# A change to a kernel

A Trainium2 kernel in Tile for eight cores. Each change is traced through the code before it is run; then its result is given, and at the end why.

## The inputs

From the reference program:

~~~python
kernel_name = 'mk_perceiver_d1_seqx_r4_5b818a'
~~~

The reference program's inputs, by name, type and shape, before any split over the cores:

~~~text
x: bfloat16 [2, 256, 256]
ctx_1024: bfloat16 [2, 4096, 256]
L0_xattn_w_q: bfloat16 [256, 1024]
L0_xattn_w_k: bfloat16 [256, 1024]
L0_xattn_w_v: bfloat16 [256, 1024]
L0_xattn_w_o: bfloat16 [1024, 256]
L0_attn_wq: bfloat16 [256, 256]
L0_attn_wk: bfloat16 [256, 256]
L0_attn_wv: bfloat16 [256, 256]
L0_attn_wo: bfloat16 [256, 256]
L0_ffn_Wg: bfloat16 [256, 8]
L0_ffn_bg: bfloat16 [8]
L0_ffn_W1: bfloat16 [8, 256, 256]
L0_ffn_b1: bfloat16 [8, 256]
L0_ffn_W2: bfloat16 [8, 256, 256]
L0_ffn_b2: bfloat16 [8, 256]
~~~

## The kernel

This version passes the check below.

~~~python
import numpy as np
import ml_dtypes
import concourse.bass as bass
import concourse.tile as tile
from concourse import mybir
BF = mybir.dt.bfloat16
F32 = mybir.dt.float32
AF = mybir.ActivationFunctionType
ALU = mybir.AluOpType
AX = mybir.AxisListType
ENG = mybir.EngineType
GROUPS = [list(range(8))]
EPS = 1e-5
BIG = 2.0**100
def input_shard_spec():
    return {}
def kernel(tc, ins, outs):
    nc = tc.nc
    x, ctx = ins["x"], ins["ctx_1024"]
    out = outs[0]
    with (
        tc.sbuf_pool(name="const", bufs=1) as cp,
        tc.sbuf_pool(name="big", bufs=1) as bp,
        tc.sbuf_pool(name="work", bufs=2) as wp,
        tc.sbuf_pool(name="probs", bufs=7) as prp,
    ):
        xs = cp.tile([128, 4, 256], BF, name="xs")
        xt = x[:, :, :].rearrange("b (t p) d -> p (b t) d", p=128)
        ctxT = bp.tile([128, 2, 8192], BF, name="ctxT")
        def load_ctx(c):
            nc.sync.dma_start_transpose(
                out=ctxT[:, :, c * 512 : (c + 1) * 512],
                in_=ctx[c // 8, (c % 8) * 512 : (c % 8 + 1) * 512, :],
            )
        ident_d = nc.inline_tensor(np.eye(128, dtype=ml_dtypes.bfloat16))
        ident = cp.tile([128, 128], BF, name="ident")
        wq = cp.tile([128, 2, 128], BF, name="wq")
        wk = cp.tile([128, 2, 128], BF, name="wk")
        wv = cp.tile([128, 2, 128], BF, name="wv")
        nc.scalar.dma_start(out=ident[:], in_=ident_d[:, :])
        nc.sync.dma_start(out=xs[:, 0:2, :], in_=xt[:, 0:2, :])
        load_ctx(0)
        pid = nc.scalar.partition_id()
        for w_t, w_d in ((wk, "L0_xattn_w_k"), (wv, "L0_xattn_w_v"), (wq, "L0_xattn_w_q")):
            nc.scalar.dma_start(
                out=w_t[:],
                in_=ins[w_d][:, bass.ds(pid * 128, 128)].rearrange("(t p) n -> p t n", p=128),
            )
        load_ctx(1)
        nc.sync.dma_start(out=xs[:, 2:4, :], in_=xt[:, 2:4, :])
        load_ctx(2)
        load_ctx(3)
        x_own = cp.tile([128, 256], BF, name="x_own")
        xv = x[:, :, :].rearrange("b (t q) d -> (b t) q d", q=128)
        wn = bp.tile([128, 3, 2, 256], BF, name="wn")
        for i, n in enumerate(("L0_attn_wq", "L0_attn_wk", "L0_attn_wv")):
            nc.sync.dma_start(out=wn[:, i], in_=ins[n][:, :].rearrange("(t p) d -> p t d", p=128))
        for c in range(4, 16):
            load_ctx(c)
        spid = nc.sync.partition_id()
        for h in range(2):
            for s in range(4):
                nc.sync.dma_start(
                    out=x_own[h * 64 + s * 16 : h * 64 + (s + 1) * 16, :], in_=xv[s, bass.ds(spid * 16, 16), :]
                )
        woT = bp.tile([128, 2, 256], BF, name="woT")
        nc.sync.dma_start_transpose(out=woT[:], in_=ins["L0_attn_wo"][:, :])
        wo1 = bp.tile([128, 8, 256], BF, name="wo1")
        w1 = bp.tile([128, 16, 256], BF, name="w1")
        w2 = bp.tile([128, 16, 256], BF, name="w2")
        maskb = bp.tile([16, 8, 256], BF, name="maskb")
        b2 = bp.tile([8, 256], BF, name="b2")
        mask_np = np.zeros((16, 8, 256), dtype=ml_dtypes.bfloat16)
        sel_np = np.zeros((16, 8), dtype=ml_dtypes.bfloat16)
        for e in range(8):
            mask_np[e, e, :] = -BIG
            mask_np[8 + e, e + 1 :, :] = -BIG
            sel_np[8 + e, e] = 1.0
            sel_np[8 + e, e + 1 :] = -1.0
        mask_d = nc.inline_tensor(mask_np)
        sel_d = nc.inline_tensor(sel_np)
        sel = cp.tile([16, 8], BF, name="sel")
        half_np = np.zeros((128, 8), dtype=np.float32)
        half_np[:64, 0:5] = (1.0, 1.0, 0.0, 0.0, 1.0)
        half_np[64:, 0:5] = (-4.0, 4.0, 2.0, 2.0, 0.0)
        half_d = nc.inline_tensor(half_np)
        hc = cp.tile([128, 8], F32, name="hc")
        wg = cp.tile([128, 2, 8], BF, name="wg")
        bg = cp.tile([1, 8], BF, name="bg")
        ones1 = cp.tile([1, 64], BF, name="ones1")
        nc.gpsimd.memset(ones1[:], 1.0)
        def late_loads():
            nc.sync.dma_start(out=wo1[:], in_=ins["L0_xattn_w_o"][:, :].rearrange("(r p) n -> p r n", p=128))
            nc.sync.dma_start(out=hc[:], in_=half_d[:, :])
            nc.sync.dma_start(out=wg[:], in_=ins["L0_ffn_Wg"][:, :].rearrange("(t p) e -> p t e", p=128))
            nc.sync.dma_start(out=bg[:], in_=ins["L0_ffn_bg"][:].rearrange("(o e) -> o e", o=1))
            nc.sync.dma_start(out=w1[:], in_=ins["L0_ffn_W1"][:, :, :].rearrange("e (t p) i -> p (e t) i", p=128))
            nc.sync.dma_start(out=w2[:], in_=ins["L0_ffn_W2"][:, :, :].rearrange("e (t p) i -> p (e t) i", p=128))
            nc.sync.dma_start(out=maskb[:], in_=mask_d[:])
            nc.sync.dma_start(out=sel[:], in_=sel_d[:, :])
            nc.sync.dma_start(out=b2[:], in_=ins["L0_ffn_b2"][:, :])
            for e in range(8):
                nc.sync.dma_start(out=maskb[8 + e : 9 + e, e, :], in_=ins["L0_ffn_b1"][e : e + 1, :])
        zero = cp.tile([128, 512], BF, name="zero")
        nc.vector.memset(zero[:], 0.0)
        pw = cp.tile([128, 4], F32, name="pw")
        nc.vector.memset(pw[:], -0.5)
        neg1 = cp.tile([128, 1], F32, name="neg1")
        nc.vector.memset(neg1[:], -1.0)
        eps_t = cp.tile([128, 1], F32, name="eps_t")
        nc.vector.memset(eps_t[:], EPS)
        va = bp.tile([128, 64, 2, 65], BF, name="va")
        nc.gpsimd.memset(va[:, :, :, 64:65], 1.0)
        oT = cp.tile([128, 8, 4, 16], BF, name="oT")
        wqkvT = bp.tile([128, 2, 768], BF, name="wqkvT")
        xc = cp.tile([128, 256], F32, name="xc")
        with (
            tc.psum_pool(name="acc", bufs=1) as accp,
            tc.psum_pool(name="ps", bufs=2) as pp,
        ):
            qT = cp.tile([128, 512], BF, name="qT")
            kT = bp.tile([128, 8192], BF, name="kT")
            xnT = cp.tile([128, 4, 2, 128], BF, name="xnT")
            xn = cp.tile([128, 4, 256], BF, name="xn")
            def warm(count, cols, tag):
                t = accp.tile([128, 512], F32, name="warm", tag=tag)
                for _ in range(count):
                    nc.tensor.matmul(t[:, :cols], zero[:, 0:128], zero[:, :cols], start=True, stop=True)
            rstd0 = cp.tile([128, 2, 2], F32, name="rstd0")
            mv0 = cp.tile([128, 4, 2], F32, name="mv0")
            def stats(b):
                st = wp.tile([128, 2, 6], F32, name="st")
                mv, rs = mv0[:, 2 * b : 2 * b + 2], rstd0[:, b]
                for t in range(2):
                    nc.vector.bn_stats(st[:, t, :], xs[:, 2 * b + t, :])
                for t in range(2):
                    nc.vector.bn_aggr(mv[:, t, :], st[:, t, :])
                nc.gpsimd.tensor_scalar(rs.rearrange("p (t o) -> p t o", o=1), mv[:, :, 1:2], EPS, None, ALU.add)
                nc.gpsimd.tensor_tensor(rs, rs, pw[:, 0:2], ALU.pow)
            def normalise(b):
                for t in range(2):
                    n = 2 * b + t
                    nc.vector.tensor_scalar(
                        xn[:, n, :], xs[:, n, :], mv0[:, n, 0:1], rstd0[:, b, t : t + 1], ALU.subtract, ALU.mult
                    )
            def turn_x(b):
                tp = accp.tile([128, 4, 128], BF, name="tp", tag="acc1")
                for t in range(2):
                    for d in range(2):
                        nc.tensor.transpose(tp[:, 2 * t + d, :], xn[:, 2 * b + t, d * 128 : (d + 1) * 128], ident[:])
                nc.vector.tensor_copy(xnT[:, 2 * b : 2 * b + 2, :, :], tp[:].rearrange("p (t d) n -> p t d n", t=2))
            def queries(b):
                qp = accp.tile([128, 256], F32, name="qp", tag="acc1")
                for d in range(2):
                    nc.tensor.matmul(qp[:], wq[:, d, :], xnT[:, 2 * b : 2 * b + 2, d, :], start=d == 0, stop=d == 1)
                nc.vector.tensor_copy(qT[:, b * 256 : (b + 1) * 256], qp[:])
            def proj_k(c, copy):
                kp = accp.tile([128, 512], F32, name="kp", tag="kp")
                sl = slice(c * 512, (c + 1) * 512)
                for d in range(2):
                    nc.tensor.matmul(kp[:], wk[:, d, :], ctxT[:, d, sl], start=d == 0, stop=d == 1)
                copy(kT[:, sl], kp[:])
            def proj_v(c, tag="vp"):
                vp = accp.tile([128, 4, 128], F32, name="vp", tag=tag)
                for t in range(4):
                    for d in range(2):
                        nc.tensor.matmul(
                            vp[:, t, :],
                            ctxT[:, d, c * 512 + t * 128 : c * 512 + (t + 1) * 128],
                            wv[:, d, :],
                            start=d == 0,
                            stop=d == 1,
                        )
                nc.vector.tensor_copy(
                    va[:, c * 4 : (c + 1) * 4, :, 0:64], vp[:].rearrange("p t (h e) -> p t h e", h=2)
                )
            def scores(i):
                b = i // 16
                sc = pp.tile([128, 2, 2, 256], F32, name="sc", tag="sc")
                for t in range(2):
                    k0 = (2 * i + t) * 128
                    for h in range(2):
                        nc.tensor.matmul(
                            sc[:, h, t, :],
                            kT[64 * h : 64 * h + 64, k0 : k0 + 128],
                            qT[64 * h : 64 * h + 64, b * 256 : (b + 1) * 256],
                            start=True,
                            stop=True,
                        )
                pr = prp.tile([128, 2, 2, 256], BF, name="pr")
                nc.scalar.activation(pr[:], sc[:], AF.Exp, scale=0.125)
                return pr
            acc = {}
            def attend(i, pr):
                b = i // 16
                if i % 16 == 0:
                    acc[b] = accp.tile([128, 2, 2, 65], F32, name="o_ps", tag=f"acc{b}")
                for t in range(2):
                    kt = 2 * i + t
                    for qt in range(2):
                        for h in range(2):
                            nc.tensor.matmul(
                                acc[b][:, qt, h, :],
                                pr[:, h, t, qt * 128 : (qt + 1) * 128],
                                va[:, kt, h, :],
                                start=(kt % 32 == 0 and qt == 0 and h == 0),
                                stop=kt % 32 == 31,
                                skip_group_check=True,
                            )
            on = [cp.tile([128, 2, 2, 64], BF, name=f"on{b}") for b in range(2)]
            def divide(b):
                rl = wp.tile([128, 2, 2, 1], F32, name="rl")
                nc.vector.reciprocal(rl[:], acc[b][:, :, :, 64:65])
                nc.vector.tensor_tensor(on[b][:], acc[b][:, :, :, 0:64], rl[:].to_broadcast([128, 2, 2, 64]), ALU.mult)
            def turn(b):
                ot = accp.tile([128, 2, 128], BF, name="ot", tag="vp" if b == 0 else "acc0")
                for t in range(2):
                    nc.tensor.transpose(ot[:, t, :], on[b][:, t, :, :], ident[:])
                nc.vector.tensor_copy(
                    oT[:, :, 2 * b : 2 * b + 2, :].rearrange("p s t q -> p t s q"),
                    ot[:].rearrange("p t (s q) -> p t s q", s=8),
                )
            wc = bp.tile([128, 3, 2, 256], BF, name="wc")
            scratch = nc.dram_tensor("wc_rows", [768, 256], BF)
            def fold_sum(src, name):
                p, n, w = src.shape
                buf = bp.tile([p, n, w // 2], F32, name=name)
                w //= 2
                nc.gpsimd.tensor_tensor(buf[:], src[:, :, :w], src[:, :, w:], ALU.add)
                while w > 1:
                    w //= 2
                    nc.gpsimd.tensor_tensor(buf[:, :, :w], buf[:, :, :w], buf[:, :, w : 2 * w], ALU.add)
                return buf[:, :, 0:1]
            def centre():
                mean = wp.tile([128, 6, 1], F32, name="wmean")
                flat = wn[:].rearrange("p i t d -> p (i t) d")
                total = fold_sum(flat, "wfold")
                nc.gpsimd.tensor_scalar(mean[:], total, -1.0 / 256.0, None, ALU.mult)
                nc.gpsimd.tensor_tensor(
                    wc[:].rearrange("p i t d -> p (i t) d"), flat, mean[:].to_broadcast([128, 6, 256]), ALU.add
                )
                nc.gpsimd.dma_start(out=scratch[:, :].rearrange("(i p) d -> p i d", p=128), in_=wc[:].rearrange("p i t d -> p (i t) d"))
                nc.sync.dma_start_transpose(out=wqkvT[:, :, 0:512], in_=scratch[0:512, :])
                nc.sync.dma_start_transpose(out=wqkvT[:, :, 512:768], in_=scratch[512:768, :])
                mx = wp.tile([128, 1], F32, name="xmean")
                total = fold_sum(x_own[:].rearrange("p (n d) -> p n d", n=1), "xfold")
                nc.gpsimd.tensor_scalar(mx[:].rearrange("p (n d) -> p n d", n=1), total, -1.0 / 256.0, None, ALU.mult)
                nc.gpsimd.tensor_scalar(xc[:], x_own[:], mx[:], None, ALU.add)
            with tc.manual_schedule(engines={ENG.PE, ENG.Activation, ENG.DVE, ENG.Pool, ENG.SP}):
                tiny = cp.tile([128, 1], F32, name="tiny")
                nc.scalar.activation(tiny[:], eps_t[:], AF.Exp)
                warm(9, 512, "acc1")
                stats(0)
                normalise(0)
                proj_k(0, nc.scalar.copy)
                turn_x(0)
                proj_v(0)
                queries(0)
                probs = {}
                def attend_chunk(c):
                    attend(2 * c, probs.pop(2 * c))
                    attend(2 * c + 1, probs.pop(2 * c + 1))
                v_next, a_next = 1, 0
                for c in range(16):
                    if c + 1 < 16:
                        proj_k(c + 1, nc.scalar.copy if c == 0 else nc.vector.tensor_copy)
                    for i in (2 * c, 2 * c + 1):
                        probs[i] = scores(i)
                    if v_next <= (c + 1 if c < 5 else c if c < 11 else c - 1):
                        proj_v(v_next)
                        v_next += 1
                    if c == 15:
                        proj_v(15, "kp")
                    if a_next <= (c - 1 if c < 8 else c - 2):
                        attend_chunk(a_next)
                        a_next += 1
                        if a_next == 8:
                            divide(0)
                        if a_next == 9:
                            turn(0)
                    if c == 0:
                        stats(1)
                    if c == 1:
                        normalise(1)
                        centre()
                        late_loads()
                    if c == 2:
                        turn_x(1)
                    if c == 3:
                        queries(1)
                nc.scalar.activation(tiny[:], eps_t[:], AF.Sqrt)
                attend_chunk(14)
                attend_chunk(15)
                divide(1)
                turn(1)
                warm(5, 512, "kp")
        g1 = cp.tile([128, 8, 64], BF, name="g1")
        with tc.collective(replica_groups=GROUPS, shared_outs=[g1[:]], sems=1) as cc:
            inc = cc.remote_dma_broadcast_einops(
                g1[:], oT[:].rearrange("p s t q -> p s (t q)"), remote_sem=cc.sems[0], rearrange="R p S f -> S p R f"
            )
            cc.wait_inc(cc.sems[0], inc, acquire=[g1[:]])
        with (
            tc.psum_pool(name="unit", bufs=4) as up,
            tc.psum_pool(name="misc", bufs=3) as mp,
            tc.psum_pool(name="idle", bufs=1) as ip,
        ):
            def warm(count, cols):
                t = ip.tile([128, 512], F32, name="warm2")
                for _ in range(count):
                    nc.tensor.matmul(t[:, :cols], zero[:, 0:128], zero[:, :cols], start=True, stop=True)
            def transpose_64(src, name, copy):
                ps = mp.tile([128, 2, 64], BF, name=name + "_ps", tag="m")
                for d in range(2):
                    nc.tensor.transpose(ps[:, d, :], src[:, d * 128 : (d + 1) * 128], ident[0:64, 0:64])
                t = wp.tile([128, 2, 64], BF, name=name)
                copy(t[:], ps[:])
                return t
            def inv_std(src, rows, name):
                st = wp.tile([rows, 6], F32, name=name + "_st")
                mv = wp.tile([rows, 2], F32, name=name + "_mv")
                r = wp.tile([rows, 1], F32, name=name)
                nc.vector.bn_stats(st[:], src)
                nc.vector.bn_aggr(mv[:], st[:])
                nc.scalar.activation(r[:], mv[:, 1:2], AF.Sqrt, bias=eps_t[:rows, :])
                nc.vector.reciprocal(r[:], r[:])
                return r, mv
            with tc.manual_schedule(engines={ENG.PE, ENG.Activation, ENG.DVE}):
                x1p = mp.tile([128, 256], F32, name="x1p", tag="m")
                for r in range(8):
                    for h in range(2):
                        nc.tensor.matmul(
                            x1p[64 * h : 64 * h + 64, :],
                            g1[:, r, :],
                            wo1[:, r, :],
                            start=r == 0,
                            stop=r == 7,
                            skip_group_check=True,
                        )
                x1c = cp.tile([128, 256], BF, name="x1c")
                nc.vector.tensor_tensor(x1c[:], x1p[:], xc[:], ALU.add)
                warm(2, 256)
                x1T = transpose_64(x1c[0:64, :], "x1T", nc.scalar.copy)
                warm(2, 256)
                rstd, mv1 = inv_std(x1c[:], 128, "rstd")
                qk = mp.tile([128, 256], F32, name="qk", tag="m")
                for d in range(2):
                    for h in range(2):
                        nc.tensor.matmul(
                            qk[64 * h : 64 * h + 64, :],
                            x1T[:, d, :],
                            wqkvT[:, d, h * 256 : (h + 1) * 256],
                            start=d == 0,
                            stop=d == 1,
                            skip_group_check=True,
                        )
                vp = mp.tile([64, 256], F32, name="vp", tag="m")
                for d in range(2):
                    nc.tensor.matmul(vp[:], x1T[:, d, :], wqkvT[:, d, 512:768], start=d == 0, stop=d == 1)
                warm(6, 512)
                sq = wp.tile([128, 256], F32, name="sq")
                nc.scalar.activation(sq[:], qk[:], AF.Square)
                rs0 = wp.tile([128, 2], F32, name="rs0")
                nc.vector.tensor_tensor(rs0[:, 0:1], rstd[:], hc[:, 0:1], ALU.mult)
                nc.vector.tensor_tensor(rs0[:, 1:2], rstd[:], rstd[:], ALU.mult)
                nrm = wp.tile([128, 16], F32, name="nrm")
                nc.vector.tensor_reduce(nrm[:], sq[:].rearrange("p (h e) -> p h e", e=16), AX.X, ALU.add)
                vn = cp.tile([64, 8, 2, 17], BF, name="vn")
                nc.gpsimd.memset(vn[:, :, :, 16:17], 1.0)
                nc.scalar.mul(vn[:, :, :, 0:16], vp[:].rearrange("p (s j e) -> p s j e", s=8, j=2), rstd[0:64, :])
                beta = wp.tile([128, 16], F32, name="beta")
                coef = wp.tile([128, 16], F32, name="coef")
                nc.vector.tensor_scalar(beta[:], nrm[:], rs0[:, 1:2], -1.0, ALU.mult, ALU.add)
                nc.vector.reciprocal(beta[:], beta[:])
                nc.vector.tensor_scalar(coef[:], beta[:], rs0[:, 0:1], None, ALU.mult)
                aug = cp.tile([128, 4, 8, 16], BF, name="aug")
                nc.gpsimd.memset(aug[:], 0.0)
                bview = beta[:].rearrange("p (s j o) -> p j s o", j=2, o=1)
                nc.gpsimd.tensor_scalar(aug[:, 1::2, :, 0:1], bview, hc[:, 1:2], hc[:, 2:3], ALU.mult, ALU.add)
                nc.scalar.activation(aug[:, 1::2, :, 1:2], bview, AF.Identity, bias=hc[:, 4:5], scale=hc[:, 3:4])
                for j in range(2):
                    nc.vector.tensor_tensor(
                        aug[:, 2 * j, :, :],
                        qk[:].rearrange("p (s j e) -> p j s e", s=8, j=2)[:, j],
                        coef[:].rearrange("p (s j o) -> p j s o", j=2, o=1)[:, j].to_broadcast([128, 8, 16]),
                        ALU.mult,
                    )
                at = mp.tile([128, 4, 128], BF, name="at", tag="m")
                for g in (1, 3, 0, 2):
                    nc.tensor.transpose(at[:, g, :], aug[:, g, :, :], ident[:])
                warm(7, 512)
                augT = cp.tile([128, 4, 128], BF, name="augT")
                nc.vector.tensor_copy(augT[:], at[:])
                x1 = cp.tile([128, 256], F32, name="x1")
                nc.vector.tensor_tensor(x1[:], x1p[:], x_own[:], ALU.add)
            d2 = cp.tile([64, 8, 128], BF, name="d2")
            v2 = cp.tile([128, 4, 34], BF, name="v2")
            with tc.collective(replica_groups=GROUPS, shared_outs=[d2[:], v2[:]], sems=2) as cc:
                inc0 = cc.remote_dma_broadcast_einops(
                    v2[:],
                    vn[:].rearrange("p s j e -> p s (j e)"),
                    remote_sem=cc.sems[0],
                    rearrange="R (s p) S e -> S (R p) s e",
                    sizes={"p": 16},
                )
                inc1 = cc.remote_dma_broadcast_einops(
                    d2[:], augT[:], remote_sem=cc.sems[1], rearrange="R (S p) g e -> S (g p) R e", sizes={"p": 16}
                )
                cc.wait_inc(cc.sems[0], inc0, acquire=[v2[:]])
                cc.wait_inc(cc.sems[1], inc1, acquire=[d2[:]])
            with tc.manual_schedule(engines={ENG.PE, ENG.Activation, ENG.DVE}):
                d2v = d2[:].rearrange("p r (c b t q) -> p c b t r q", c=2, b=2, t=2)
                k2 = [cp.tile([64, 2, 8, 16], BF, name=f"k2_{b}") for b in range(2)]
                nc.vector.tensor_copy(k2[0][:], d2v[:, 1, 0])
                nc.gpsimd.tensor_copy(k2[1][:], d2v[:, 1, 1])
                us, rr, ss, wgt = [], [], [], []
                for n in range(4):
                    b, j = n // 2, n % 2
                    u = up.tile([128, 2, 256], F32, name="u", tag="u")
                    for t in range(2):
                        nc.tensor.matmul(
                            u[:, t, :],
                            k2[b][32 * j : 32 * j + 32, t, :, :],
                            d2v[32 * j : 32 * j + 32, 0, b],
                            start=True,
                            stop=True,
                        )
                    us.append(u[:].rearrange("p t q -> p (t q)"))
                    rr.append(bp.tile([128, 512], F32, name=f"cm{n}"))
                    ss.append(bp.tile([128, 512], F32, name=f"rt{n}"))
                    wgt.append(bp.tile([128, 2, 2, 128], BF, name=f"wgt{n}"))
                warm(15, 512)
                def cosh_v(n):
                    nc.vector.tensor_scalar(rr[n][:], us[n], 1.0, 1.0, ALU.add, ALU.max)
                def square_a(n):
                    nc.scalar.activation(ss[n][:], rr[n][:], AF.Square)
                def root_c(n):
                    nc.scalar.activation(ss[n][:], ss[n][:], AF.Sqrt, bias=neg1[:])
                def weight_p(n):
                    nc.gpsimd.tensor_tensor(
                        wgt[n][:].rearrange("p t a q -> p (t a q)"), rr[n][:], ss[n][:], ALU.subtract
                    )
                def clamp_a(n):
                    nc.scalar.activation(rr[n][:], us[n], AF.Relu)
                def square_v(n):
                    nc.vector.scalar_tensor_tensor(ss[n][:], rr[n][:], 2.0, rr[n][:], ALU.add, ALU.mult)
                def root_u(n):
                    nc.scalar.activation(ss[n][:], ss[n][:], AF.Sqrt)
                def weight_v(n):
                    nc.vector.scalar_tensor_tensor(
                        wgt[n][:].rearrange("p t a q -> p (t a q)"), rr[n][:], 1.0, ss[n][:], ALU.add, ALU.subtract
                    )
                def cosh2_v(n):
                    nc.vector.tensor_tensor(ss[n][:], rr[n][:], rr[n][:], ALU.mult)
                def weight_c(n):
                    nc.vector.tensor_tensor(
                        wgt[n][:].rearrange("p t a q -> p (t a q)"), rr[n][:], ss[n][:], ALU.subtract
                    )
                for f, n in (
                    (cosh_v, 0), (clamp_a, 2), (cosh_v, 1), (square_a, 0), (clamp_a, 3), (square_v, 2), (cosh2_v, 1),
                    (root_c, 0), (square_v, 3), (weight_p, 0), (root_u, 2), (root_c, 1), (weight_v, 2), (root_u, 3),
                    (weight_c, 1), (weight_v, 3),
                ):
                    f(n)
                o2 = mp.tile([128, 4, 2, 17], F32, name="o2", tag="m")
                for b in range(2):
                    for j in range(2):
                        for tq in range(2):
                            for tk in range(2):
                                nc.tensor.matmul(
                                    o2[:, 2 * b + tq, j, :],
                                    wgt[2 * b + j][:, tk, tq, :],
                                    v2[:, 2 * b + tk, j * 17 : (j + 1) * 17],
                                    start=tk == 0,
                                    stop=tk == 1,
                                )
                warm(5, 512)
                r2 = wp.tile([128, 4, 2, 1], F32, name="r2")
                on2 = cp.tile([128, 4, 32], BF, name="on2")
                nc.vector.reciprocal(r2[:], o2[:, :, :, 16:17])
                nc.vector.tensor_tensor(
                    on2[:].rearrange("p s (j e) -> p s j e", j=2),
                    o2[:, :, :, 0:16],
                    r2[:].to_broadcast([128, 4, 2, 16]),
                    ALU.mult,
                )
            d3 = cp.tile([64, 8, 32], BF, name="d3")
            with tc.collective(replica_groups=GROUPS, shared_outs=[d3[:]], sems=1) as cc:
                inc = cc.remote_dma_broadcast_einops(
                    d3[:], on2[:], remote_sem=cc.sems[0], rearrange="R (S p) s e -> S (s p) R e", sizes={"p": 16}
                )
                cc.wait_inc(cc.sems[0], inc, acquire=[d3[:]])
            with tc.manual_schedule(engines={ENG.PE, ENG.Activation, ENG.DVE}):
                d3T = transpose_64(d3[:].rearrange("p r e -> p (r e)"), "d3T", nc.vector.tensor_copy)
                warm(2, 256)
                x2p = mp.tile([128, 256], F32, name="x2p", tag="m")
                for d in range(2):
                    for h in range(2):
                        nc.tensor.matmul(
                            x2p[64 * h : 64 * h + 64, :],
                            d3T[:, d, :],
                            woT[:, d, :],
                            start=d == 0,
                            stop=d == 1,
                            skip_group_check=True,
                        )
                warm(7, 512)
                x2 = cp.tile([128, 256], F32, name="x2")
                nc.vector.tensor_tensor(x2[:], x2p[:], x1[:], ALU.add)
                x2h = cp.tile([128, 128], F32, name="x2h")
                nc.gpsimd.tensor_copy(x2h[0:64, :], x2[0:64, 0:128])
                nc.gpsimd.tensor_copy(x2h[64:128, :], x2[64:128, 128:256])
                xn2 = wp.tile([64, 256], BF, name="xn2")
                sd2, mv2 = inv_std(x2[0:64, :], 64, "sd2")
                nc.scalar.activation(tiny[:], eps_t[:], AF.Gelu)
                nc.vector.tensor_scalar(xn2[:], x2[0:64, :], mv2[:, 0:1], sd2[:], ALU.subtract, ALU.mult)
                xn2T = transpose_64(xn2, "xn2T", nc.vector.tensor_copy)
                warm(2, 256)
                lg = mp.tile([64, 8], F32, name="lg", tag="m")
                nc.tensor.matmul(lg[:], ones1[:], bg[:], start=True, stop=False)
                for d in range(2):
                    nc.tensor.matmul(lg[:], xn2T[:, d, :], wg[:, d, :], start=False, stop=d == 1)
                m8 = wp.tile([64, 8], F32, name="m8")
                nc.vector.max(m8[:], lg[:])
                oh = wp.tile([64, 2, 8], BF, name="oh")
                nc.vector.tensor_scalar(oh[:, 0, :], lg[:], m8[:, 0:1], None, ALU.is_lt)
                nc.vector.tensor_scalar(oh[:, 1, :], lg[:], m8[:, 0:1], None, ALU.is_equal)
                ohT = wp.tile([16, 64], BF, name="ohT")
                parts = (range(0, 6), range(6, 12), range(12, 16))
                hps = [up.tile([128, 6, 64], F32, name=f"hp{q}", tag="u") for q in range(3)]
                hT = [cp.tile([128, 6, 64], BF, name=f"hT{q}") for q in range(3)]
                for q, part in enumerate(parts):
                    if q == 2:
                        ohp = mp.tile([16, 64], BF, name="ohp", tag="m")
                        nc.tensor.transpose(ohp[:], oh[:].rearrange("p a e -> p (a e)"), ident[0:64, 0:64])
                        nc.vector.tensor_copy(ohT[:], ohp[:])
                    for i, k in enumerate(part):
                        for d in range(2):
                            nc.tensor.matmul(
                                hps[q][:, i, :],
                                w1[:, 2 * (k // 2) + d, (k % 2) * 128 : (k % 2 + 1) * 128],
                                xn2T[:, d, :],
                                start=i == 0 and d == 0,
                                stop=False,
                                skip_group_check=True,
                            )
                for q, part in enumerate(parts):
                    for i, k in enumerate(part):
                        nc.tensor.matmul(
                            hps[q][:, i, :],
                            maskb[:, k // 2, (k % 2) * 128 : (k % 2 + 1) * 128],
                            ohT[:],
                            start=False,
                            stop=True,
                            skip_group_check=True,
                        )
                    n = len(part)
                    nc.scalar.activation(hT[q][:, :n], hps[q][:, :n], AF.Gelu)
                first = mp.tile([8, 64], F32, name="first", tag="m")
                nc.tensor.matmul(first[:], sel[:], ohT[:], start=True, stop=True)
                firstT = wp.tile([8, 64], BF, name="firstT")
                nc.vector.tensor_scalar(firstT[:], first[:], 0.0, None, ALU.max)
                y = mp.tile([128, 128], F32, name="y", tag="m")
                for k in range(16):
                    for h in range(2):
                        nc.tensor.matmul(
                            y[64 * h : 64 * h + 64, :],
                            hT[k // 6][:, k % 6, :],
                            w2[:, k, h * 128 : (h + 1) * 128],
                            start=k == 0,
                            stop=False,
                            skip_group_check=True,
                        )
                    if k == 7:
                        for h in range(2):
                            nc.tensor.matmul(
                                y[64 * h : 64 * h + 64, :],
                                firstT[:],
                                b2[:, h * 128 : (h + 1) * 128],
                                start=False,
                                stop=False,
                                skip_group_check=True,
                            )
                yo = cp.tile([128, 128], BF, name="yo")
                nc.vector.tensor_tensor(yo[:], y[:], x2h[:], ALU.add)
            fin = [cp.tile([128, 2, 256], BF, name=f"fin{b}") for b in range(2)]
            with tc.collective(replica_groups=GROUPS, shared_outs=[fin[0][:], fin[1][:]], sems=2) as cc:
                inc = [0, 0]
                for b in range(2):
                    for h in range(2):
                        inc[b] += cc.remote_dma_broadcast_einops(
                            fin[b][:, :, h * 128 : (h + 1) * 128],
                            yo[64 * h + 32 * b : 64 * h + 32 * b + 32, :],
                            remote_sem=cc.sems[b],
                            repeat="R (s p) f -> S (R p) s f",
                            sizes={"p": 16},
                        )
                for b in range(2):
                    cc.wait_inc(cc.sems[b], inc[b], acquire=[fin[b][:]])
            for b in range(2):
                (nc.sync, nc.scalar)[b].dma_start(out=out[b, :, :].rearrange("(t p) d -> p t d", p=128), in_=fin[b][:])
~~~

## The check

Each version is built for the chip and then run in the instruction-level simulator with its race detector on. The run must end, and the outputs must be finite and agree with the reference within bounds. A version can fail by a data race, a semaphore race, a deadlock, NaN or inf, wrong values, a read of memory that it has not written, or a refusal by the build. The simulator fills memory that was never written with NaN and refuses most reads of bytes that still belong to an earlier tile. Tile gives a tile its slot at its first write; tiles of one tag take their slots in the order in which the code first writes them, while other ready work may be reordered; a deadlock over slots is found when the kernel is built. The race detector takes semaphore waits and drains, with what follows from them, as order. Queue order serves between TensorE's matmuls and transposes, except in the row-tile case below; on another engine it does not order a compute instruction's write after an earlier compute instruction's read, whatever the distance. It also counts as data races, when nothing orders them, two engines on one PSUM bank and 32-partition quadrant, reads included; two matmuls from different row tiles of one tiling mode into one bank and quadrant; and two Pool instructions in which different Q7 cores both read or both write the same 16 partitions, the cores being counted from each operand's start partition. A wait on an engine's compute instruction covers its earlier compute instructions. Most reads of SBUF or PSUM bytes last written under another tensor's name are refused, padding included.

## Change 1, to the kernel above

~~~diff
--- before.py
+++ after.py
@@ -12,6 +12,7 @@
 GROUPS = [list(range(8))]
 EPS = 1e-5
 BIG = 2.0**100
+SUM_MIN, SUM_MAX = 1e-20, 1e30
 def input_shard_spec():
     return {}
 def kernel(tc, ins, outs):
@@ -105,6 +106,11 @@
         nc.vector.memset(zero[:], 0.0)
         pw = cp.tile([128, 4], F32, name="pw")
         nc.vector.memset(pw[:], -0.5)
+        okay = cp.tile([128, 24], BF, name="okay")
+        ones128 = cp.tile([128, 1], BF, name="ones128")
+        nc.gpsimd.memset(ones128[:], 1.0)
+        flag = cp.tile([1, 16], F32, name="flag")
+        nc.gpsimd.memset(flag[:], 0.0)
         neg1 = cp.tile([128, 1], F32, name="neg1")
         nc.vector.memset(neg1[:], -1.0)
         eps_t = cp.tile([128, 1], F32, name="eps_t")
@@ -212,6 +218,13 @@
                 rl = wp.tile([128, 2, 2, 1], F32, name="rl")
                 nc.vector.reciprocal(rl[:], acc[b][:, :, :, 64:65])
                 nc.vector.tensor_tensor(on[b][:], acc[b][:, :, :, 0:64], rl[:].to_broadcast([128, 2, 2, 64]), ALU.mult)
+            def check_sums(b):
+                total = acc[b][:, :, :, 64:65].rearrange("p t h o -> p (t h o)")
+                ge = wp.tile([128, 4], BF, name="ge")
+                nc.vector.tensor_scalar(ge[:], total, SUM_MIN, None, ALU.is_ge)
+                nc.vector.scalar_tensor_tensor(
+                    okay[:, 4 * b : 4 * b + 4], total, SUM_MAX, ge[:], ALU.is_le, ALU.mult
+                )
             def turn(b):
                 ot = accp.tile([128, 2, 128], BF, name="ot", tag="vp" if b == 0 else "acc0")
                 for t in range(2):
@@ -278,6 +291,7 @@
                             divide(0)
                         if a_next == 9:
                             turn(0)
+                            check_sums(0)
                     if c == 0:
                         stats(1)
                     if c == 1:
@@ -293,6 +307,7 @@
                 attend_chunk(15)
                 divide(1)
                 turn(1)
+                check_sums(1)
                 warm(5, 512, "kp")
         g1 = cp.tile([128, 8, 64], BF, name="g1")
         with tc.collective(replica_groups=GROUPS, shared_outs=[g1[:]], sems=1) as cc:
@@ -388,9 +403,18 @@
                 at = mp.tile([128, 4, 128], BF, name="at", tag="m")
                 for g in (1, 3, 0, 2):
                     nc.tensor.transpose(at[:, g, :], aug[:, g, :, :], ident[:])
-                warm(7, 512)
                 augT = cp.tile([128, 4, 128], BF, name="augT")
                 nc.vector.tensor_copy(augT[:], at[:])
+                gt = wp.tile([128, 16], BF, name="gt")
+                nc.vector.tensor_scalar(gt[:], beta[:], 0.0, None, ALU.is_gt)
+                nc.vector.scalar_tensor_tensor(okay[:, 8:24], beta[:], 1.0, gt[:], ALU.is_le, ALU.mult)
+                warm(5, 512)
+                cnt = mp.tile([1, 24], F32, name="cnt", tag="m")
+                nc.tensor.matmul(cnt[:], ones128[:], okay[:], start=True, stop=True)
+                warm(2, 512)
+                tot = wp.tile([1, 1], F32, name="tot")
+                nc.vector.tensor_reduce(tot[:], cnt[:], AX.X, ALU.add)
+                nc.vector.tensor_scalar(flag[:, 0:1], tot[:], 128.0 * 24 - 0.5, None, ALU.is_lt)
                 x1 = cp.tile([128, 256], F32, name="x1")
                 nc.vector.tensor_tensor(x1[:], x1p[:], x_own[:], ALU.add)
             d2 = cp.tile([64, 8, 128], BF, name="d2")
@@ -485,11 +509,16 @@
                     ALU.mult,
                 )
             d3 = cp.tile([64, 8, 32], BF, name="d3")
-            with tc.collective(replica_groups=GROUPS, shared_outs=[d3[:]], sems=1) as cc:
+            flags = cp.tile([1, 8, 16], F32, name="flags")
+            with tc.collective(replica_groups=GROUPS, shared_outs=[d3[:], flags[:]], sems=2) as cc:
                 inc = cc.remote_dma_broadcast_einops(
                     d3[:], on2[:], remote_sem=cc.sems[0], rearrange="R (S p) s e -> S (s p) R e", sizes={"p": 16}
                 )
+                inc1 = cc.remote_dma_broadcast_einops(
+                    flags[:], flag[:], remote_sem=cc.sems[1], repeat="R p f -> S p R f"
+                )
                 cc.wait_inc(cc.sems[0], inc, acquire=[d3[:]])
+                cc.wait_inc(cc.sems[1], inc1, acquire=[flags[:]])
             with tc.manual_schedule(engines={ENG.PE, ENG.Activation, ENG.DVE}):
                 d3T = transpose_64(d3[:].rearrange("p r e -> p (r e)"), "d3T", nc.vector.tensor_copy)
                 warm(2, 256)
@@ -525,6 +554,8 @@
                 oh = wp.tile([64, 2, 8], BF, name="oh")
                 nc.vector.tensor_scalar(oh[:, 0, :], lg[:], m8[:, 0:1], None, ALU.is_lt)
                 nc.vector.tensor_scalar(oh[:, 1, :], lg[:], m8[:, 0:1], None, ALU.is_equal)
+                bad = cp.tile([1, 1], mybir.dt.int32, name="bad")
+                nc.vector.tensor_reduce(bad[:], flags[:, :, 0:1].rearrange("p r f -> p (r f)"), AX.X, ALU.add)
                 ohT = wp.tile([16, 64], BF, name="ohT")
                 parts = (range(0, 6), range(6, 12), range(12, 16))
                 hps = [up.tile([128, 6, 64], F32, name=f"hp{q}", tag="u") for q in range(3)]
@@ -599,3 +630,6 @@
                     cc.wait_inc(cc.sems[b], inc[b], acquire=[fin[b][:]])
             for b in range(2):
                 (nc.sync, nc.scalar)[b].dma_start(out=out[b, :, :].rearrange("(t p) d -> p t d", p=128), in_=fin[b][:])
+        reg = nc.values_load(bad[0:1, 0:1], min_val=0, max_val=8)
+        with tc.If(reg > 0):
+            nc.sync.dma_start(out=out[0, :, :].rearrange("(t p) d -> p t d", p=128), in_=fin[0][:])
~~~

### Trace

1. The hunks, in the diff's order.
   - `SUM_MIN, SUM_MAX`: two Python floats.
   - New `cp` tiles: `okay` [128,24] BF, `ones128` [128,1] BF, `flag` [1,16] F32. Pool memsets cover the last two.
   - `check_sums(b)`: two DVE instructions that read column 64 of `acc[b]` in PSUM and write `okay[:, 4b:4b+4]` through `ge` (pool `wp`). It is called after `turn(0)` and `turn(1)`.
   - `warm(7)` becomes 5 + 2. Between them a matmul writes `cnt` [1,24], tag "m". DVE also writes `gt`, `okay[:, 8:24]`, `tot` and `flag[:, 0:1]`.
   - The third collective gains `flags` [1,8,16] and a second semaphore.
   - `bad` [1,1] int32 is reduced from `flags`.
   - At the end come `values_load`, `tc.If(reg > 0)` and a second store of `out[0]`.

2. `check_sums(0)`: does it read a bank already handed on? `acc[0]` has tag "acc0". The next tile of that tag is `ot` in `turn(1)`, since `turn(0)` uses "vp". `turn(0)` and `check_sums(0)` both run when `a_next == 9`. Chunks 0 to 7 have then ended, with `stop` at kt 31. Chunk 8 starts `acc[1]` in "acc1", another tile and so another bank. The DVE read stands long before `turn(1)`'s first write, which waits for the release. It closes.

3. `check_sums(1)`: "acc1" gets no tile after `o_ps`, because `turn(1)` takes "acc0" and the last `warm` takes "kp". PE's transposes in `turn(1)` write the acc0 bank while DVE reads the acc1 bank, so no bank is shared. No PE instruction waits on something behind this check in a circle.

4. Operands of `check_sums`. `total` is [128,2,2,1] with steps 130, 65 and 1, so t and h merge into step 65, count 4. Only the first operand lies in PSUM and `ge` is in SBUF, so the Trainium skill's limit of one PSUM tensor input per VectorE instruction holds. The outputs are SBUF bf16 values of 0 or 1, which are exact. `ge` has two slots for two uses.

5. Is all of `okay` written before the matmul? Columns 0:4, 4:8 and 8:24 come from b = 0, b = 1 and the beta check: 4 + 4 + 16 = 24. `ones128` has its memset. Tile tracks these writes for the PE read. No byte is left unwritten.

6. Tag "m" has three slots; does `cnt` find one?
   - `x1p`, `x1T_ps` and `qk` fill the three.
   - `x1p` lives until `x1`, which stands after the new code.
   - `vp` takes the slot of `x1T_ps`, free after its copy.
   - `at` takes the slot of `vp` after `scalar.mul`, or that of `qk` if free by then.
   - `cnt` comes after the last read of `qk`, the second `aug` product, and PE's transposes already need that product. So a slot is free without `x1p`.

   In engine order, PE runs transposes, warm 5, `cnt`, warm 2. DVE runs `augT`, `gt`, `okay`, `tot`, `flag`, `x1`. `cnt` needs `okay`, and `okay` needs only `beta`. `tot` needs `cnt`. No cycle forms. Later `o2` can take the slot of `at`, `cnt` or `x1p`.

7. Banks around `cnt`: `warm2` writes pool "idle", a separate bank. DVE reads the `cnt` bank after its matmul. The matmul has K=128, M=1, N=24 and starts with `start=True`, so stale bits do not count. `tot` and `flag` are F32.

8. Does the beta test hold, and does it matter? `beta` is 1/(nrm·rstd² − 1). The sign depends on whether the squared norm exceeds 1, and the inputs' scale is not printed. If the norm is below 1, beta is negative, `gt` is 0 and `flag` becomes 1. `flag` feeds only `flags`, `bad` and the branch. The branch writes the same `fin[0]` to the same `out[0]`, so either result leaves the values unchanged.

9. `flag` on the wire: sixteen floats, the memset giving columns 0:16 and DVE column 0. The memset precedes in program order as a Tile dependency. Pool writes it once, at partition 0, so no second Q7 core overlaps. The broadcast fills `flags[0, R, 0:16]` for R = 0..7: 8 × 16 = 128 floats, the whole tile.

10. Semaphores: `d3` uses `cc.sems[0]` with `inc`, and `flags` uses `cc.sems[1]` with a fresh `inc1`. Each is waited on with its own `acquire`, and both tiles are in `shared_outs`. No increment of one can meet the other's wait. The second collective's `inc1` was consumed before it is rebound.

11. `bad`: the reduce reads eight floats at step 16 and writes int32 in SBUF. The sum is 0 to 8, exact in fp32, and within `min_val=0, max_val=8`. Would the builder object to an int32 sum? The output has 4 bytes and the Trainium skill does not name such a refusal for a reduction; it rejects int32 for the accumulator read, which is a different instruction. No printed line refuses it, but this remains a risk.

12. The tail: `bad` is a `cp` tile and that pool is still open at the indentation of `reg`. The register load depends on the DVE write, which Tile tracks. Every core receives the same eight flags, so all branch alike, and there is no collective inside the `If`. If taken, the store writes `out[0]` a second time. The Trainium skill says that two DMAs on one queue are not ordered, so the WAW needs a completion wait, and Tile's access tracking on `out` supplies it. `fin[0]` is only read.

13. Removed waits: none, as only `warm(7, 512)` is split and the total stays 7. Growth in SBUF is about 1 KiB per partition.

14. Weighing: no certain fault was found. The riskiest accesses are the int32 reduce with its register load, and the repeated store of `out[0]`. The first is closed by the 4-byte output and the range 0 to 8, the second by Tile's dependency on `out` and by identical data. The PSUM reuse closes at the `turn(1)` release and the last `qk` read. The forecast is that the version passes.

Verdict before the run: it passes the check (chance of passing: 75 in 100).

### Result

The version was refused by the build.

~~~text
ValueError: Not accumulating in float32! This might be a precision bug. Fix or silence `with nc.allow_low_precision(reason=...):`
~~~

## Trying a fix

The message refuses an accumulation whose result is not float32. It names no line. The change adds two sums: `tot`, which is F32, and `nc.vector.tensor_reduce(bad[:], ..., AX.X, ALU.add)`, whose output `bad` is int32. The older `nrm` reduction is F32 too, so the `bad` line sets it off. Step 11 raised the question and step 14 closed it by the 4-byte output and the range 0 to 8, but the builder judges the dtype, not the value. The repair has to sum in float32 and still give `values_load` an int32 word. A separate `tensor_copy` converts the finished sum without accumulating. Silencing the refusal would step round it.

~~~diff
--- before.py
+++ after.py
@@ -556,5 +556,7 @@
                 nc.vector.tensor_scalar(oh[:, 1, :], lg[:], m8[:, 0:1], None, ALU.is_equal)
                 bad = cp.tile([1, 1], mybir.dt.int32, name="bad")
-                nc.vector.tensor_reduce(bad[:], flags[:, :, 0:1].rearrange("p r f -> p (r f)"), AX.X, ALU.add)
+                bad_f = cp.tile([1, 1], F32, name="bad_f")
+                nc.vector.tensor_reduce(bad_f[:], flags[:, :, 0:1].rearrange("p r f -> p (r f)"), AX.X, ALU.add)
+                nc.vector.tensor_copy(bad[:], bad_f[:])
                 ohT = wp.tile([16, 64], BF, name="ohT")
                 parts = (range(0, 6), range(6, 12), range(12, 16))
~~~

All printed add reductions now end in F32, so this refusal should go. The sum is a whole number from 0 to 8, which the copy turns into int32 exactly. `bad_f` costs one small SBUF tile, and Tile orders the reduce, the copy and the register load. The build stopped early, so `values_load`, the `If` and the repeated store of `out[0]` are still untested; they are the main remaining risk. Chance of passing: 77 in 100.

The patched version passed the check.

The pass confirms that the F32 sum with a separate copy cures the fault for the check, that `values_load`, the `If` and the repeated store build, and that the version ends with the right values. It does not show whether the `If` was taken and the repeated store ran, since both paths leave the same values; the patched version was not run on a chip. The patch adds one small tile and one copy, gives up no part of the change, and leaves no other printed adding reduction to mend.

## Why change 1 failed

The rule that decides the case comes from the builder's message: an adding reduction has to write float32, whatever the range of its values, unless the code silences the check with `nc.allow_low_precision`. Before the change the kernel's one `tensor_reduce`, into `nrm`, wrote F32. The arithmetic was not at stake, since the Trainium skill's VectorE page gives fp32 internal compute, exact for integers below 2^24. The patch therefore meets a check on the output dtype and mends no wrong sum.

On a chip. The build refuses this version, so no program exists and nothing reaches a chip.

The trace in hindsight. Step 11 went wrong. It asked the right question, "Would the builder object to an int32 sum?", and then answered it with "No printed line refuses it, but this remains a risk", which rests on the absence of a rule. Step 14 then closed the risk by "the 4-byte output and the range 0 to 8", though a dtype check does not look at the range.

Step 6 holds: a slot is free for `cnt` without `x1p`, and the patched version keeps those lines and passes, so no deadlock arose there. Step 13's "about 1 KiB" of growth is given without a sum, but it holds as a round upper figure: the new tiles are small, the largest being `flags` with 8 × 16 × 4 = 512 bytes per partition.

To carry over. When a change adds a `tensor_reduce` with `ALU.add`, check that its output tile is float32: unless the check is silenced, the builder refuses an int32 output even when the sum is small and exact, and a separate copy can convert it afterwards.
